# A change to a kernel

A Trainium2 kernel in Tile. Each change is traced through the code before it is run; then its result is given, and at the end why.

## The inputs

From the reference program:

~~~python
kernel_name = 'mk_adj_resnorm_d1_adj_256_054488'
def setup_inputs(seed: int = 0):
    np.random.seed(seed)
    _w = jnp.asarray
    def _rec_inputs():
        import jax
        import jax.numpy as jnp
        _gk = jax.random.key(seed)
        x = -7.109e-05 + 0.9999 * jax.random.normal(jax.random.fold_in(_gk, 1), (8, 2048, 256), jnp.float32)
        _a = jax.random.bernoulli(jax.random.fold_in(_gk, 2), 0.00390625, (2048, 2048))
        _a = jnp.logical_or(_a, jnp.swapaxes(_a, -1, -2))
        _a = jnp.logical_or(_a, jnp.eye(2048, dtype=bool))
        adj = _a.astype(jnp.int32)
        return x, adj
    x, adj = _rec_inputs()
    def _L0_gnn_setup():
        import jax, jax.numpy as jnp
        import numpy as np
        EPS = 1e-05
        def _layernorm(x, g, b):
            mu = jnp.mean(x, axis=-1, keepdims=True)
            var = jnp.mean(jnp.square(x - mu), axis=-1, keepdims=True)
            return (x - mu) * jax.lax.rsqrt(var + EPS) * g + b
        key = jax.random.key(seed)
        ks = jax.random.split(key, 8)
        F, N, C, H = (4096, 64, 256, 8)
        x = jax.random.normal(ks[0], (F, N, C), dtype=jnp.float32)
        adj = jax.random.randint(ks[1], (N, N), 0, 2, dtype=jnp.int32)
        adj = jnp.maximum(adj, jnp.eye(N, dtype=jnp.int32))
        s = 1.0 / np.sqrt(C)
        w_qkv = jax.random.normal(ks[2], (C, 3 * C), dtype=jnp.float32) * s
        w1 = jax.random.normal(ks[3], (C, C), dtype=jnp.float32) * s
        b1 = jnp.zeros((C,), dtype=jnp.float32)
        w2 = jax.random.normal(ks[4], (C, C), dtype=jnp.float32) * s
        b2 = jnp.zeros((C,), dtype=jnp.float32)
        ln1_g = jnp.ones((C,), jnp.float32)
        ln1_b = jnp.zeros((C,), jnp.float32)
        ln2_g = jnp.ones((C,), jnp.float32)
        ln2_b = jnp.zeros((C,), jnp.float32)
        return {'x': x, 'adj': adj, 'w_qkv': w_qkv, 'ln1_g': ln1_g, 'ln1_b': ln1_b, 'ln2_g': ln2_g, 'ln2_b': ln2_b, 'w1': w1, 'b1': b1, 'w2': w2, 'b2': b2}
    _L0_gnn_all = _L0_gnn_setup()
    _L0_gnn_in = {k: v for k, v in _L0_gnn_all.items() if k in ('w_qkv', 'ln1_g', 'ln1_b', 'ln2_g', 'ln2_b', 'w1', 'b1', 'w2', 'b2', )}
    del _L0_gnn_all
    return {
        "x": x,
        "adj": adj,
        "L0_gnn_w_qkv": _L0_gnn_in["w_qkv"],
        "L0_gnn_ln1_g": _L0_gnn_in["ln1_g"],
        "L0_gnn_ln1_b": _L0_gnn_in["ln1_b"],
        "L0_gnn_ln2_g": _L0_gnn_in["ln2_g"],
        "L0_gnn_ln2_b": _L0_gnn_in["ln2_b"],
        "L0_gnn_w1": _L0_gnn_in["w1"],
        "L0_gnn_b1": _L0_gnn_in["b1"],
        "L0_gnn_w2": _L0_gnn_in["w2"],
        "L0_gnn_b2": _L0_gnn_in["b2"],
    }
~~~

## The kernel

This version passes the check below. Parts that the changes do not touch are left out, as marked.

~~~python
import math
from collections import deque
from contextlib import ExitStack
import concourse.bass as bass
import concourse.tile as tile
from concourse import mybir
from concourse._compat import with_exitstack
from concourse.masks import make_identity
F32 = mybir.dt.float32
BF16 = mybir.dt.bfloat16
I32 = mybir.dt.int32
I8 = mybir.dt.int8
F8 = mybir.dt.float8e5
AF = mybir.ActivationFunctionType
ALU = mybir.AluOpType
AX = mybir.AxisListType
P = 128
H = 8
D = 32
CH = 512
EPS = 1e-5
SUM_MIN = 1e-25
SUM_MAX = 1e19
BANK, MORE, WAIT, TURNED, ROOM, INPUTS = -1, -2, -3, -4, -5, -10
STEP, UNIT, TURN, KEPT = 2200, 1024, 1400, 2200
MASKED = -57344.0
CODE = -5.0
BIG = 2.0 ** 64
LOWEST = -3.0e38
def stats(nc, small, t, mhalf):
    st = small.tile([P, nc.vector.BN_STATS_DIM], F32, name="st")
    nc.vector.bn_stats(st, t)
    mv = small.tile([P, nc.vector.BN_AGGR_DIM], F32, name="mv")
    nc.vector.bn_aggr(mv, st)
    rs = small.tile([P, 1], F32, name="rs")
    nc.gpsimd.tensor_scalar(rs, mv[:, 1:2], EPS, 1.0, op0=ALU.add, op1=ALU.mult)
    nc.gpsimd.tensor_tensor(rs, rs, mhalf, ALU.pow)
    return mv, rs
def in_columns(nc, out, lhsT, rhs, start, stop):
    for r in range(0, P, D):
        nc.tensor.matmul(out[r:r + D], lhsT[:, r:r + D], rhs, start=start, stop=stop)
def normalize(nc, dst, t, mv, rs):
    nc.vector.tensor_scalar(dst, t, mv[:, 0:1], rs, op0=ALU.subtract, op1=ALU.mult)
@with_exitstack
def fast_path(ctx, tc, cst, x, adj, out, RS):
    nc = tc.nc
    F, N, C = x.shape
    NCK, TPC, MB = N // CH, CH // P, N // P
    LD = 3
    dp = ctx.enter_context(tc.tile_pool(name="dp", bufs=1, space=bass.MemoryType.DRAM))
    mkp = ctx.enter_context(tc.tile_pool(name="mkp", bufs=MB // 2 + 1))
    ld = ctx.enter_context(tc.tile_pool(name="ld", bufs=LD))
    kp = ctx.enter_context(tc.tile_pool(name="kp", bufs=3 * NCK - 1))
    qp = ctx.enter_context(tc.tile_pool(name="qp", bufs=4))
    vp = ctx.enter_context(tc.tile_pool(name="vp", bufs=3 * NCK - 1))
    pp = ctx.enter_context(tc.tile_pool(name="pp", bufs=12))
    work = ctx.enter_context(tc.tile_pool(name="work", bufs=1))
    yp = ctx.enter_context(tc.tile_pool(name="yp", bufs=2))
    op = ctx.enter_context(tc.tile_pool(name="op", bufs=1))
    small = ctx.enter_context(tc.tile_pool(name="small", bufs=4))
    ps_s = [ctx.enter_context(tc.tile_pool(name=f"ps_s{i}", bufs=1, space=bass.MemoryType.PSUM)) for i in range(3)]
    ps_x = [ctx.enter_context(tc.tile_pool(name=f"ps_x{i}", bufs=1, space=bass.MemoryType.PSUM)) for i in range(2)]
    ctx.enter_context(tc.manual_schedule())
    ident, identb, wqkv, w1s, w2s = cst["ident"], cst["identb"], cst["wqkv"], cst["w1s"], cst["w2s"]
    state = {"pair": 0, "side": None, "turn": 0, "turned": False, "holder": None, "tails": 0, "credit": 0}
    def columns(out, lhsT, rhs, start, stop):
        state["credit"] -= 4 * out.shape[-1]
        in_columns(nc, out, lhsT, rhs, start, stop)
    def transposes(ps, src, ident=ident):
        state["credit"] -= TURN
        for j, s in enumerate(src):
            nc.tensor.transpose(ps[:, j * P:(j + 1) * P], s, ident)
    def score_pair():
        i = state["pair"]
        state["pair"] = (i + 1) % 3
        return ps_s[i].tile([P, 2, CH], F32, name=f"s{i}")
    def bank(dt=F32):
        shape = [P, CH] if dt == F32 else [P, 2, CH]
        if state["side"] is not None:
            i = 1 - state["side"]
            return ps_x[i].tile(shape, dt, name=f"x{i}")
        i = state["turn"]
        state["turn"] = (i + 1) % 5
        pool = ps_s[i] if i < 3 else ps_x[i - 3]
        return pool.tile(shape, dt, name=f"s{i}" if i < 3 else f"x{i - 3}")
    live = [None] * LD
    def take(shape, dt):
        live.pop(0)
        live.append(ld.tile(shape, dt, name="in"))
        return live[-1]
    def give(t):
        live[:] = [None if u is t else u for u in live]
    MD = dp.tile([NCK, MB // 2, P, 2 * CH // 4], I32, name="md")
    MK, MADE, spare = {}, {(qc, b) for qc in range(2) for b in range(MB)}, deque()
    def words(mask):
        return mask.rearrange("p b q -> p (b q)").bitcast(I32)
    def mask_piece(t, qc, k):
        MK[t, qc, k] = mkp.tile([P, 2, CH], F8, name="mask")
        return MK[t, qc, k]
    def mask_blocks(qc, mc, cv, to=None):
        for half in range(2):
            yield BANK
# ... lines 103 to 114 left out
    def mask_job(n):
        while not spare:
            yield 1
        part = spare.popleft()
        qc, b = divmod(n + 2 * MB, MB)
        col = part.bitcast(I32).rearrange("p (j m) -> p j m", j=TPC)
        nc.sync.dma_start(col, adj[qc * CH:(qc + 1) * CH, b * P:(b + 1) * P].rearrange("(j p) m -> p j m", p=P))
        yield 3
        cv = part.bitcast(BF16)[:, 0:CH]
        nc.scalar.copy(cv, part.bitcast(I32))
        yield 1
        yield BANK
        ps = bank(BF16)[:, 0, :]
        state["credit"] -= TURN // 2
        for j in range(TPC):
            nc.tensor.transpose(ps[:, j * P:(j + 1) * P], cv[:, j * P:(j + 1) * P], identb)
        m = part[:, CH // 2:3 * CH // 4].bitcast(F8)
        nc.vector.tensor_scalar(m.bitcast(I8), ps, 0.0, CODE, op0=ALU.is_le, op1=ALU.mult)
        yield 1
        nc.sync.dma_start(MD[qc, b // 2, :, b % 2 * P:(b % 2 + 1) * P], m.bitcast(I32))
        MADE.add((qc, b))
        yield 3
        if n < MB or any(part is u for u in parts[0:2]):
            spare.append(part)
    def load_mask(f, qc, k):
        nc.sync.dma_start(words(mask_piece(f, qc, k)), MD[qc, k])
    QT, KT, V, XT = {}, {}, {}, {}
    XD = [dp.tile([NCK, P, 2, CH], F32, name=f"xd{f}") for f in range(F)]
    def queries(f, c, xT):
        for g in range(2):
            yield from channels(QT, qp, "qT", (f, c, g), xT, g * P)
    def turn_rows(xc, xT):
        for a in range(2):
            yield BANK
            ps = bank()
            transposes(ps, [xc[:, j, a * P:(a + 1) * P] for j in range(TPC)])
            nc.scalar.copy(xT[:, a, :], ps)
    def turn(f, c):
        yield INPUTS - 2
        xc, xT = take([P, TPC, C], F32), take([P, 2, CH], F32)
        nc.sync.dma_start(xc, x[f, c * CH:(c + 1) * CH, :].rearrange("(j p) c -> p j c", p=P))
        yield 5
        yield from turn_rows(xc, xT)
        give(xc)
        yield 1
        nc.sync.dma_start(XD[f][c], xT)
        XT[f, c] = xT
        give(xT)
    def channels(store, pool, name, key, xT, k0):
        yield BANK
        ps = bank()
        for a in range(2):
            if a:
                yield MORE
            columns(ps, wqkv[:, a, k0:k0 + P], xT[:, a, :], start=(a == 0), stop=(a == 1))
        store[key] = pool.tile([P, CH], F32, name=name)
        nc.scalar.copy(store[key], ps)
    def reload(f, c):
        while (f, c) not in XT:
            yield 1
        yield INPUTS - 1
        xT = take([P, 2, CH], F32)
        nc.sync.dma_start(xT, XD[f][c])
        yield 5
        return xT
    def project(f, c, g, xT=None):
        if xT is None:
            xT = yield from reload(f, c)
            while len(KT) < (2 * f + g) * NCK + c:
                yield 1
        yield from channels(KT, kp, "kT", (f, c, g), xT, C + g * P)
        yield BANK
        ps = bank()
        for j in range(TPC):
            if j:
                yield MORE
            for a in range(2):
                columns(ps[:, j * P:(j + 1) * P], xT[:, a, j * P:(j + 1) * P],
                        wqkv[:, a, 2 * C + g * P:2 * C + (g + 1) * P], start=(a == 0), stop=(a == 1))
        v = vp.tile([P, TPC, P], F32, name="v")
        nc.scalar.copy(v, ps.rearrange("p (j c) -> p j c", c=P))
        V[f, c, g] = v
        give(xT)
    PT, O, OT, RC, DT = {}, {}, {}, {}, {}
    def scores(item):
        f, qc, g, mb = item
        pt = PT[item] = pp.tile([P, 4, CH], F32, name="p")
        ps2 = [score_pair() for _ in range(2)]
        for half in (1, 0):
            for j in range(2):
                r = D * (2 * half + j)
                nc.tensor.matmul(ps2[half][:, j, :], KT[f, mb // TPC, g][r:r + D, (mb % TPC) * P:(mb % TPC + 1) * P],
                                 QT[f, qc, g][r:r + D, :], start=True, stop=True)
        for half, ps in enumerate(ps2):
            nc.vector.tensor_tensor(pt[:, 2 * half:2 * half + 2, :], ps,
                                    MK[f, qc, mb // 2][:, mb % 2, None, :].to_broadcast([P, 2, CH]), ALU.add)
    def exponentials(item):
        nc.scalar.activation(PT[item], PT[item], AF.Exp, scale=1.0 / math.sqrt(D))
    LAST = MB - 1
    def values(item):
        f, qc, g, mb = item
        grp = (f, qc, g)
        if mb == 0:
            i = state["side"]
            O[grp] = ps_x[i].tile([P, CH], F32, name=f"x{i}")
        for h in range(4):
            r = D * h
            nc.tensor.matmul(O[grp][r:r + D, :], V[f, mb // TPC, g][:, mb % TPC, r:r + D], PT[item][:, h, :],
                             start=(mb == 0), stop=(mb == LAST))
        if mb == LAST:
            OT[grp] = op.tile([P, CH], F32, name=f"oT{g}")
            nc.scalar.copy(OT[grp], O.pop(grp))
    POOLED = (0, 3, 6, 8, 10, 12, 14)
    MOVED = ((1, 4, 7, 11), (2, 5, 9, 13))
    ALONE = 15
    ENDED = MB - 5
    SUM = 4
    def add_up(item):
        f, qc, g, mb = item
        for chain in MOVED:
            if mb in chain[1:] and not ((f, qc, g) == items[-1][:3] and mb >= ENDED):
                nc.gpsimd.dma_start(PT[f, qc, g, chain[0]], PT.pop(item), accum_op=ALU.add)
        if mb in POOLED[1:] and not ((f, qc, g) == items[-1][:3] and mb >= ENDED):
            first = PT[f, qc, g, POOLED[0]]
            nc.gpsimd.tensor_tensor(first, first, PT.pop(item), ALU.add)
    def norm(t, per=1):
        mv = small.tile([P, TPC, nc.vector.BN_AGGR_DIM], F32, name="mv")
        for j in range(TPC):
            st = small.tile([P, nc.vector.BN_STATS_DIM], F32, name="st")
            nc.vector.bn_stats(st, t[:, j, :])
            nc.vector.bn_aggr(mv[:, j, :], st)
            if j % per == per - 1:
                yield 1
        rs = small.tile([P, TPC], F32, name="rs")
        nc.gpsimd.tensor_scalar(rs, mv[:, :, 1], EPS, 1.0, op0=ALU.add, op1=ALU.mult)
        nc.gpsimd.tensor_tensor(rs, rs, cst["mhalf"], ALU.pow)
        nb = small.tile([P, TPC], F32, name="nb")
        nc.gpsimd.tensor_tensor(nb, mv[:, :, 0], rs, ALU.mult)
        nc.gpsimd.tensor_scalar(nb, nb, -1.0, 1.0, op0=ALU.mult, op1=ALU.mult)
        yield 2
        for j in range(TPC):
            nc.scalar.activation(t[:, j, :], t[:, j, :], AF.Identity, bias=nb[:, j:j + 1], scale=rs[:, j:j + 1])
            if j % per == per - 1:
                yield 1
    def rows(v):
        return v[:, None, :].to_broadcast([P, TPC, C])
    def denominator(f, qc, g, ready):
        grp = (f, qc, g)
        blocks = [ALONE, MOVED[0][0], POOLED[0], MOVED[1][0]]
        late = {2: ready - 1, 3: ready}
        if (f, qc, g) == items[-1][:3]:
            blocks = [POOLED[0], 11, 12, MOVED[0][0], 13, 14, MOVED[1][0], 15]
            late = {n: len(items) - k for n, k in ((2, 2), (3, 1), (4, 1), (5, 0), (6, 0), (7, 0))}
        yield BANK
        ps = bank()
        for n, block in enumerate(blocks):
            if n:
                yield MORE
            while state["now"] < late.get(n, 0):
                yield WAIT
            term = PT.pop((f, qc, g, block))
            state["credit"] -= 4 * CH
            for h in range(4):
                r = D * h
                nc.tensor.matmul(ps[r:r + D, :], cst["halves"][:, g, :], term[:, h, :], start=(n == 0), stop=(n == len(blocks) - 1))
        if g == 0:
            DT[f, qc] = op.tile([P, CH], F32, name="dT")
            nc.scalar.copy(DT[f, qc], ps)
            return
        dT = DT.pop((f, qc))
        nc.vector.tensor_tensor(dT, ps, dT, ALU.add)
        yield 1
        yield BANK
        ps = bank()
        transposes(ps, [dT[:, j::TPC] for j in range(TPC)])
        rc = RC[f, qc] = op.tile([P, TPC, H], F32, name="rc")
        den = ps.rearrange("p (j c) -> p j c", c=P)[:, :, ::D // 2]
        nc.vector.reciprocal(rc, den)
        nc.vector.tensor_tensor(RS[:, 0], RS[:, 0], den, ALU.add)
        nc.vector.tensor_tensor(RS[:, 1], RS[:, 1], den, ALU.min)
        begin = items.index((f, qc, g, LAST)) + SUM + 2
        start(begin, outcome(f, qc) if (f, qc) != (F - 1, NCK - 1) else finish(f, qc), begin)
    def outcome(f, qc):
        yield ROOM
        state["tails"] += 1
        xin = x[f, qc * CH:(qc + 1) * CH, :].rearrange("(p j) c -> p j c", p=P)
        y = yp.tile([P, TPC, C], F32, name="y")
        yield from divide(f, qc, y)
        nc.gpsimd.dma_start(y, xin, accum_op=ALU.add)
        begin = items.index((f, qc, 1, LAST)) + SUM + 2
        if (f, qc) == (F - 1, NCK - 2):
            xb = take([P, TPC, C], F32)
            nc.sync.dma_start(xb, xin)
            start(begin + 8, tail(f, qc, y, xin, 2, xb), begin + 11)
        else:
            start(begin + 10, tail(f, qc, y, xin), begin + 26)
    def divide(f, qc, y):
        rc = RC.pop((f, qc))
        for gg in range(2):
            oT = OT.pop((f, qc, gg))
            yield BANK
            ps = bank()
            transposes(ps, [oT[:, j::TPC] for j in range(TPC)])
            nc.vector.tensor_tensor(y[:, :, gg * P:(gg + 1) * P].rearrange("p j (h d) -> p j h d", d=D),
                                    ps.rearrange("p (j h d) -> p j h d", h=4, d=D),
                                    rc[:, :, gg::2, None].to_broadcast([P, TPC, 4, D]), ALU.mult)
    def tail(f, qc, y, xin, per=1, xb=None):
        yield from norm(y, per)
        yield from feed_forward(y)
        if xb is not None:
            nc.gpsimd.tensor_tensor(xb, xb, rows(cst["be2r"]), ALU.add)
        yield 1
        z = y
        yield from norm(z, per)
        nc.gpsimd.tensor_tensor(z, z, rows(cst["g2r"]), ALU.mult)
        yield 1
        nc.gpsimd.tensor_tensor(z, z, rows(cst["be2r"]) if xb is None else xb, ALU.add)
        yield 1
        if xb is None:
            nc.gpsimd.dma_start(z, xin, accum_op=ALU.add)
            yield 7
        yield from norm(z, per)
        nc.sync.dma_start(out[f, qc * CH:(qc + 1) * CH, :].rearrange("(p j) c -> p j c", p=P), z)
        state["tails"] -= 1
    def half_stats(t):
        mv = small.tile([P, 2, nc.vector.BN_AGGR_DIM], F32, name="mv")
        for j in range(2):
            st = small.tile([P, nc.vector.BN_STATS_DIM], F32, name="st")
            nc.vector.bn_stats(st, t[:, j, :])
            nc.vector.bn_aggr(mv[:, j, :], st)
        rs = small.tile([P, 2], F32, name="rs")
        nc.gpsimd.tensor_scalar(rs, mv[:, :, 1], EPS, 1.0, op0=ALU.add, op1=ALU.mult)
        nc.gpsimd.tensor_tensor(rs, rs, cst["mhalf"][:, 0:2], ALU.pow)
        return mv, rs
    def half_norm(t, mv, rs):
        nb = small.tile([P, 2], F32, name="nb")
        nc.vector.scalar_tensor_tensor(nb, mv[:, :, 0], -1.0, rs, op0=ALU.mult, op1=ALU.mult)
        for j in range(2):
            nc.scalar.activation(t[:, j, :], t[:, j, :], AF.Identity, bias=nb[:, j:j + 1], scale=rs[:, j:j + 1])
    def half_rows(h, y, xr, xb, yT, hT, dst):
        own = slice(2 * h, 2 * h + 2)
        q = slice(2 * h * P, 2 * (h + 1) * P)
        y, xr, xb = y[:, own], xr[:, own], xb[:, own]
        def row2(v):
            return v[:, None, :].to_broadcast([P, 2, C])
        nc.vector.tensor_tensor(y, y, xr, ALU.add)
        if h:
            yield
        found = half_stats(y)
        yield
        half_norm(y, *found)
        nc.gpsimd.tensor_tensor(xr, y, row2(cst["g1r"]), ALU.mult)
        nc.gpsimd.tensor_tensor(xr, xr, row2(cst["be1b2r"]), ALU.add)
        yield
        ps = bank()
        transposes(ps, [y[:, j, a * P:(a + 1) * P] for a in range(2) for j in range(2)])
        for a in range(2):
            nc.scalar.activation(yT[:, a, q], ps[:, a * 2 * P:(a + 1) * 2 * P], AF.Identity,
                                 bias=cst["be1c"][:, a:a + 1], scale=cst["g1c"][:, a:a + 1])
        yield
        ps = bank()
        for d in range(2):
            for a in range(2):
                columns(ps[:, d * 2 * P:(d + 1) * 2 * P], w1s[:, a, d * P:(d + 1) * P], yT[:, a, q], start=(a == 0), stop=(a == 1))
            nc.scalar.activation(hT[:, d, q], ps[:, d * 2 * P:(d + 1) * 2 * P], AF.Relu, bias=cst["b1s"][:, d:d + 1], scale=1.0)
        yield
        ps = bank()
        for j in range(2):
            for d in range(2):
                columns(ps[:, j * C:(j + 1) * C], hT[:, d, (2 * h + j) * P:(2 * h + j + 1) * P], w2s[:, d, :],
                        start=(d == 0), stop=(d == 1))
        z = y
        nc.vector.tensor_tensor(z, ps.rearrange("p (b c) -> p b c", c=C), xr, ALU.add)
        found = half_stats(z)
        yield
        half_norm(z, *found)
        yield
        nc.vector.tensor_tensor(z, z, row2(cst["g2r"]), ALU.mult)
        nc.vector.tensor_tensor(z, z, xb, ALU.add)
        found = half_stats(z)
        yield
        half_norm(z, *found)
        nc.sync.dma_start(dst[:, own], z)
    def finish(f, qc):
        y = yp.tile([P, TPC, C], F32, name="y")
        xr, xb = state["rows"]
        yield from divide(f, qc, y)
        yT, hT = (work.tile([P, 2, CH], F32, name=n) for n in ("turned", "hT"))
        dst = out[f, qc * CH:(qc + 1) * CH, :].rearrange("(p j) c -> p j c", p=P)
        both = [half_rows(h, y, xr, xb, yT, hT, dst) for h in range(2)]
        while both:
            for e in list(both):
                if next(e, both) is both:
                    both.remove(e)
            yield 1
    def feed_forward(y):
        yield TURNED
        state["turned"] = True
        yT = work.tile([P, 2, CH], F32, name="turned")
        for a in range(2):
            yield BANK
            ps = bank()
            transposes(ps, [y[:, j, a * P:(a + 1) * P] for j in range(TPC)])
            nc.scalar.activation(yT[:, a, :], ps, AF.Identity, bias=cst["be1c"][:, a:a + 1], scale=cst["g1c"][:, a:a + 1])
        yield 1
        nc.gpsimd.tensor_tensor(y, y, rows(cst["g1r"]), ALU.mult)
        yield 1
        nc.gpsimd.tensor_tensor(y, y, rows(cst["be1b2r"]), ALU.add)
        hT = work.tile([P, 2, CH], F32, name="hT")
        for d in range(2):
            yield BANK
            ps = bank()
            for a in range(2):
                if a:
                    yield MORE
                columns(ps, w1s[:, a, d * P:(d + 1) * P], yT[:, a, :], start=(a == 0), stop=(a == 1))
            nc.scalar.activation(hT[:, d, :], ps, AF.Relu, bias=cst["b1s"][:, d:d + 1], scale=1.0)
        state["turned"] = False
        yield 1
        z = y
        for jj in range(0, TPC, 2):
            yield BANK
            ps = bank()
            for j in range(jj, jj + 2):
                if j > jj:
                    yield MORE
                for d in range(2):
                    columns(ps[:, (j - jj) * C:(j - jj + 1) * C], hT[:, d, j * P:(j + 1) * P], w2s[:, d, :],
                            start=(d == 0), stop=(d == 1))
            nc.vector.tensor_tensor(z[:, jj:jj + 2, :], ps.rearrange("p (b c) -> p b c", c=C), z[:, jj:jj + 2, :], ALU.add)
    fill = []
    def start(t, gen, due):
        fill.append([t, gen, 1, due])
        fill.sort(key=lambda e: e[3])
    def resume(e, t):
        e[2] = next(e[1], None)
        state["holder"] = e if e[2] in (MORE, WAIT) else None if state["holder"] is e else state["holder"]
        if e[2] is None:
            fill.remove(e)
        elif e[2] > 0:
            e[0] = t + e[2]
    def advance(t, finish=False):
        state["credit"] = min(max(state["credit"], 0) + STEP, KEPT)
        state["now"] = t
        free = not state["holder"]
        def more():
            if state["holder"] and state["holder"][2] == WAIT:
                return False
            due = [e[3] for e in fill if e[2] == BANK and e[0] <= t or e is state["holder"]]
            return finish or state["credit"] >= UNIT or min(due) <= t
        if state["holder"]:
            resume(state["holder"], t)
            while state["holder"] and more():
                resume(state["holder"], t)
        inputs = True
        for e in list(fill):
            while e[2] is not None and e[0] <= t and e is not state["holder"]:
                if e[2] == BANK:
                    if not free or not more():
                        break
                    free = False
                elif e[2] < INPUTS:
                    inputs = inputs and not any(u is not None for u in live[:INPUTS - e[2]])
                    if not inputs:
                        break
                elif e[2] == TURNED and state["turned"] or e[2] == ROOM and state["tails"] == 2:
                    break
                resume(e, t)
            while e is state["holder"] and more():
                resume(e, t)
    items = [(f, qc, g, mb) for f in range(F) for qc in range(NCK) for g in range(2) for mb in range(MB)]
    LEAD = 2
    FRAME = 2 * NCK * MB
    def ask(f, c):
        xT = yield from reload(f, c)
        yield from queries(f, c, xT)
        give(xT)
    NEXT = {1: [(turn, 0)], 2: [(ask, 1)], 20: [(turn, 1)], 34: [(ask, 2)], 40: [(project, 0, 0)], 50: [(turn, 2)],
            60: [(project, 1, 0)], 66: [(ask, 3)], 72: [(turn, 3)], 80: [(project, 2, 0)], 98: [(ask, 0)], 100: [(project, 3, 0)],
            104: [(project, 0, 1)], 108: [(project, 1, 1)], 112: [(project, 2, 1)], 116: [(project, 3, 1)]}
    LATER = {80: [], 100: [(project, 2, 0)], 104: [(project, 3, 0)], 108: [(project, 0, 1)], 112: [(project, 1, 1)],
             116: [(project, 2, 1)], 120: [(project, 3, 1)]}
    def begin():
        todo = deque((qc, c) for qc in range(2) for c in range(NCK))
        rows, cols = [], deque()
        def fetch():
            if todo:
                qc, c = todo.popleft()
                t = pp.tile([P, 4, CH], F32, name="p").bitcast(I32)
                nc.sync.dma_start(t, adj[qc * CH:(qc + 1) * CH, c * CH:(c + 1) * CH].rearrange("(j p) m -> p j m", p=P))
                cols.append((qc, c, t))
        for c in range(NCK):
            rows.append(pp.tile([P, 4, CH], F32, name="p"))
# ... lines 508 to 511 left out
        while cols:
            qc, c, col = cols.popleft()
            if c % 2 == 0:
                two = pp.tile([P, 4, CH], F32, name="p").rearrange("p a q -> p (a q)").bitcast(BF16)
# ... lines 516 to 528 left out
            elif qc == 1:
                yield from project(0, c, 1, xT)
            if qc and c % 2 == 0:
                out4 = take([P, 4, 2, CH], F8)
                give(out4)
            yield from mask_blocks(qc, c, cv, [out4[:, c % 2 * 2 + i] for i in range(2)] if qc else None)
            if (qc, c) == (1, NCK - 1):
                for k in range(LEAD):
                    scores(items[k])
                exponentials(items[0])
    for _ in begin():
        pass
    state["side"] = 0
    n_mask = 0
    both = yp.tile([P, TPC, C], F32, name="y").rearrange("p j c -> p (j c)")
    parts = [kp.tile([P, CH], F32, name="kT"), vp.tile([P, TPC, P], F32, name="v").rearrange("p j c -> p (j c)"),
             both[:, 0:CH], both[:, CH:2 * CH]]
    spare.extend(parts)
    for t, (f, qc, g, mb) in enumerate(items):
        if g == 1 and mb % 2 and (f + 1 < F or qc + 1 < NCK):
            t0 = t
            while not {((qc + 1) % NCK, b) for b in (mb - 1, mb)} <= MADE:
                advance(t0, finish=True)
                t0 += 1
            load_mask(f + (qc + 1) // NCK, (qc + 1) % NCK, mb // 2)
        while n_mask < 2 * MB and t >= 2 + 9 * n_mask // 4:
            start(t, mask_job(n_mask), 3 * MB - 2 + n_mask if n_mask < MB else 4 * MB - 2 + n_mask)
            n_mask += 1
        for what, *which in (NEXT if f else {**NEXT, **LATER}).get(t % FRAME, []):
            to = f if what is ask and which[0] else f + 1
            if to < F:
                at = (0, 0, 0) if what is turn else (which[0], 0, 0) if what is ask else (0, which[1], which[0] * TPC)
                start(t, what(to, *which), t + 3 * MB if what is turn else items.index((to, *at)) - LEAD - 1)
        if t == len(items) - MB // 2:
            xr, xb = state["rows"] = [take([P, TPC, C], F32) for _ in range(2)]
            nc.sync.dma_start(xr, x[f, qc * CH:(qc + 1) * CH, :].rearrange("(p j) c -> p j c", p=P))
        if t == len(items) - 2:
            nc.gpsimd.tensor_tensor(xb, xr, rows(cst["be2r"]), ALU.add)
        if t:
            advance(t)
        if t + 1 < len(items):
            exponentials(items[t + 1])
        if t + LEAD < len(items):
            nf, _, ng, nmb = items[t + LEAD]
            t0 = t
            while (nf, nmb // TPC, ng) not in V:
                advance(t0, finish=True)
                t0 += 1
            scores(items[t + LEAD])
        values(items[t])
        add_up(items[t])
        if mb == LAST and t + 1 < len(items):
            start(t + 2, denominator(f, qc, g, t + SUM), t + SUM + 4)
        if t == len(items) - 3:
            start(t, denominator(f, qc, g, t), t)
    t = len(items)
    state["side"] = None
    while fill:
        t += 1
        advance(t, finish=True)
@with_exitstack
def general_path(ctx, tc, cst, x, adj, out):
    nc = tc.nc
    F, N, C = x.shape
    NT, NCK, TPC = N // P, N // CH, CH // P
    keep = ctx.enter_context(tc.tile_pool(name="gkeep", bufs=1))
    wk = ctx.enter_context(tc.tile_pool(name="gwork", bufs=1))
    small = ctx.enter_context(tc.tile_pool(name="gsmall", bufs=2))
    psp = ctx.enter_context(tc.tile_pool(name="gps", bufs=2, space=bass.MemoryType.PSUM))
    ident = cst["ident"]
    wqkv, w1s, w2s = cst["wqkv"], cst["w1s"], cst["w2s"]
    qsel = keep.tile([P, 2], F32, name="qsel")
    for i in range(4):
        for par in range(2):
            nc.gpsimd.memset(qsel[i * D:(i + 1) * D, par:par + 1], 1.0 / math.sqrt(D) / BIG if i % 2 == par else 0.0)
    KT = keep.tile([P, 2, N], F32, name="gk")
    QT = keep.tile([P, 2, N], F32, name="gq")
    V = keep.tile([P, NT, C], F32, name="gv")
    with tc.For_i(0, F, 1) as f:
        for c in range(NCK):
            xc = wk.tile([P, TPC, C], F32, name="gx")
            nc.sync.dma_start(xc, x[bass.ds(f, 1), c * CH:(c + 1) * CH, :].rearrange("o (j p) c -> p (o j) c", p=P))
            xT = wk.tile([P, 2, CH], F32, name="gxT")
            ps = psp.tile([P, 2, CH], F32, name="g")
            for a in range(2):
                for j in range(TPC):
                    nc.tensor.transpose(ps[:, a, j * P:(j + 1) * P], xc[:, j, a * P:(a + 1) * P], ident)
            nc.scalar.copy(xT, ps)
            for dst, k0 in ((KT, C), (QT, 0)):
                ps = psp.tile([P, 2, CH], F32, name="g")
# ... lines 619 to 623 left out
            ps = psp.tile([P, 2, CH], F32, name="g")
# ... lines 625 to 630 left out
        with tc.For_i(0, N, P) as n0:
            xs = wk.tile([P, C], F32, name="gxs")
            nc.sync.dma_start(xs, x[bass.ds(f, 1), bass.ds(n0, P), :].rearrange("o p c -> p (o c)"))
            ai = wk.tile([P, N], I32, name="gai")
            nc.sync.dma_start(ai, adj[bass.ds(n0, P), :])
            adjs = wk.tile([P, N], F32, name="gadj")
            nc.vector.tensor_scalar(adjs, ai, 0.0, -1.0, op0=ALU.is_le, op1=ALU.mult)
            q = wk.tile([P, 2, P], F32, name="gqn")
            nc.vector.tensor_copy(q, QT[:, :, bass.ds(n0, P)])
            qz = wk.tile([P, 2, 2, P], F32, name="gqz")
            for par in range(2):
                nc.vector.tensor_scalar(qz[:, :, par, :], q, qsel[:, par:par + 1], None, op0=ALU.mult)
            y = wk.tile([P, C], F32, name="gy")
            for h in range(H):
                g, i = divmod(h, 4)
                j, par = divmod(i, 2)
                sm = wk.tile([P, N], F32, name="gsm")
                mx = small.tile([P, NCK], F32, name="gmx")
                for mc in range(NCK):
                    ps = psp.tile([P, CH], F32, name="g")
# ... lines 651 to 655 left out
                nb = small.tile([P, 1], F32, name="gnb")
                nc.vector.tensor_reduce(nb, mx, AX.X, ALU.max, negate=True)
                sums = small.tile([P, 1], F32, name="gsum")
                nc.scalar.activation(sm, sm, AF.Exp, bias=nb, scale=1.0, accum_out=sums)
                rsum = small.tile([P, 1], F32, name="grs")
                nc.vector.reciprocal(rsum, sums)
                o = psp.tile([P, D], F32, name="go")
                for mc in range(NCK):
                    pt = psp.tile([P, TPC, P], F32, name="g")
                    for r in range(TPC):
                        nc.tensor.transpose(pt[:, r, :], sm[:, mc * CH + r * P:mc * CH + (r + 1) * P], ident)
                    pts = wk.tile([P, TPC, P], F32, name="gpt")
# ... lines 668 to 677 left out
            py = psp.tile([P, 2, P], F32, name="g")
            for a in range(2):
                nc.tensor.transpose(py[:, a, :], y[:, a * P:(a + 1) * P], ident)
            yT = wk.tile([P, 2, P], F32, name="gyT")
            nc.scalar.copy(yT, py)
            ph = psp.tile([P, 2, P], F32, name="g")
# ... lines 684 to 686 left out
            hT = wk.tile([P, 2, P], F32, name="ghT")
            for d in range(2):
                nc.scalar.activation(hT[:, d, :], ph[:, d, :], AF.Relu, bias=cst["b1s"][:, d:d + 1], scale=1.0)
            pf = psp.tile([P, C], F32, name="g")
            for d in range(2):
                nc.tensor.matmul(pf, hT[:, d, :], w2s[:, d, :], start=(d == 0), stop=(d == 1))
            z = wk.tile([P, C], F32, name="gz")
# ... lines 694 to 719 left out
):
    nc = tc.nc
    F, N, C = x.shape
    assert C == H * D == 2 * P and N % CH == 0
    NCK, TPC = N // CH, CH // P
    const = ctx.enter_context(tc.tile_pool(name="const", bufs=1))
    cst = {}
    def weight(name, src):
        t = cst[name] = const.tile([P, 2, src.shape[1]], F32, name=name)
        nc.scalar.dma_start(t, src.rearrange("(a p) k -> p a k", p=P))
    def row_of(pool, name, v):
        t = cst[name] = pool.tile([P, C], F32, name=name)
        nc.gpsimd.dma_start(t, bass.AP(tensor=v.tensor, offset=v.offset, ap=[[0, P], [1, C]]))
    def cols_of(name, v):
        t = cst[name] = const.tile([P, 2], F32, name=name)
        nc.gpsimd.dma_start(t, v.rearrange("(a p) -> p a", p=P))
# ... lines 736 to 743 left out
    with tc.tile_pool(name="tmp", bufs=1) as tmp:
        row_of(tmp, "b2r", b2)
        nc.gpsimd.tensor_tensor(cst["be1b2r"], cst["be1b2r"], cst.pop("b2r"), ALU.add)
    cst["ident"] = const.tile([P, P], F32, name="ident")
    make_identity(nc, cst["ident"])
    cst["identb"] = const.tile([P, P], BF16, name="identb")
    nc.vector.tensor_copy(cst["identb"], cst["ident"])
    cst["ones"] = const.tile([P, D], F32, name="ones")
    nc.gpsimd.memset(cst["ones"], 1.0)
    cst["mhalf"] = const.tile([P, TPC], F32, name="mhalf")
    nc.gpsimd.memset(cst["mhalf"], -0.5)
    cst["halves"] = const.tile([P, 2, D], F32, name="halves")
# ... lines 756 to 758 left out
    RS = const.tile([P, 2, TPC, H], F32, name="RS")
# ... lines 760 to 762 left out
    with tc.tile_pool(name="gd", bufs=1) as gd, \
            tc.tile_pool(name="gdp", bufs=1, space=bass.MemoryType.PSUM) as gdp:
        ok = gd.tile([P, 2], F32, name="ok")
# ... lines 766 to 769 left out
        ps = gdp.tile([2, 1], F32, name="okp")
        nc.tensor.matmul(ps, ok, cst["ones"][:, 0:1], start=True, stop=True)
        n_ok = gd.tile([2, 1], F32, name="nok")
        nc.vector.tensor_copy(n_ok, ps)
        ps1 = gdp.tile([1, 1], F32, name="okq")
        nc.tensor.matmul(ps1, n_ok, cst["ones"][0:2, 0:1], start=True, stop=True)
        bad = gd.tile([1, 1], I32, name="bad")
        nc.vector.tensor_scalar(bad, ps1, 2.0 * P, None, op0=ALU.is_lt)
        flag = nc.values_load(bad[0:1, 0:1], min_val=0, max_val=1)
    with tc.If(flag > 0):
        with tc.tile_pool(name="grow", bufs=1) as grow:
# ... lines 781 to 783 left out
_PRE = "L0_gnn_"
_INS = ["x", "adj"] + [_PRE + n for n in ("w_qkv", "ln1_g", "ln1_b", "ln2_g", "ln2_b", "w1", "b1", "w2", "b2")]
_OUTS = [((8, 2048, 256), "float32")]
def kernel(**inputs):
# ... lines 788 to 794 left out
    for name in _INS:
        a = _np.ascontiguousarray(inputs[name])
        arrays[f"in_{name}_dram"] = a
        args.append(nc.dram_tensor(f"in_{name}_dram", a.shape, _mybir.dt.from_np(a.dtype), kind="ExternalInput").ap())
    for i, (shape, dtype) in enumerate(_OUTS):
        dt = _mybir.dt.from_np(_np.dtype(dtype))
        args.append(nc.dram_tensor(f"out_{i}_dram", shape, dt, kind="ExternalOutput").ap())
# ... lines 802 to 806 left out
~~~

## The check

Each version is built for the chip and then run in the instruction-level simulator with its race detector on. The run must end, and the outputs must be finite and agree with the reference within bounds. A version can fail by a data race, a semaphore race, a deadlock, NaN or inf, wrong values, a read of memory that it has not written, or a refusal by the build. The simulator fills memory that was never written with NaN and refuses most reads of bytes that still belong to an earlier tile. Tile gives a tile its slot at its first write; tiles of one tag take their slots in the order in which the code first writes them, while other ready work may be reordered; a deadlock over slots is found when the kernel is built. The race detector takes semaphore waits and drains, with what follows from them, as order. Queue order serves between TensorE's matmuls and transposes, except in the row-tile case below; on another engine it does not order a compute instruction's write after an earlier compute instruction's read, whatever the distance. It also counts as data races, when nothing orders them, two engines on one PSUM bank and 32-partition quadrant, reads included; two matmuls from different row tiles of one tiling mode into one bank and quadrant; and two Pool instructions in which different Q7 cores both read or both write the same 16 partitions, the cores being counted from each operand's start partition. A wait on an engine's compute instruction covers its earlier compute instructions. Most reads of SBUF or PSUM bytes last written under another tensor's name are refused, padding included.

## Change 1, to the kernel above

~~~diff
--- before.py
+++ after.py
@@ -153,7 +153,7 @@
         yield INPUTS - 2
         xc, xT = take([P, TPC, C], F32), take([P, 2, CH], F32)
         nc.sync.dma_start(xc, x[f, c * CH:(c + 1) * CH, :].rearrange("(j p) c -> p j c", p=P))
-        yield 5
+        yield 7
         yield from turn_rows(xc, xT)
         give(xc)
         yield 1
@@ -195,11 +195,28 @@
         nc.scalar.copy(v, ps.rearrange("p (j c) -> p j c", c=P))
         V[f, c, g] = v
         give(xT)
+    ENDING = (F - 1, NCK - 1, 1)
+    HQ = CH // 2
     PT, O, OT, RC, DT = {}, {}, {}, {}, {}
     def scores(item):
         f, qc, g, mb = item
         pt = PT[item] = pp.tile([P, 4, CH], F32, name="p")
         ps2 = [score_pair() for _ in range(2)]
+        if item[:3] == ENDING:
+            h, k = divmod(mb, MB // 2)
+            for b in range(2):
+                m = 2 * k + b
+                for half in (1, 0):
+                    for j in range(2):
+                        r = D * (2 * half + j)
+                        nc.tensor.matmul(ps2[half][:, j, b * HQ:(b + 1) * HQ],
+                                         KT[f, m // TPC, g][r:r + D, (m % TPC) * P:(m % TPC + 1) * P],
+                                         QT[f, qc, g][r:r + D, h * HQ:(h + 1) * HQ], start=True, stop=True)
+            for half, ps in enumerate(ps2):
+                nc.vector.tensor_tensor(pt[:, 2 * half:2 * half + 2, :].rearrange("p a (b q) -> p a b q", b=2),
+                                        ps.rearrange("p a (b q) -> p a b q", b=2),
+                                        MK[f, qc, k][:, None, :, h * HQ:(h + 1) * HQ].to_broadcast([P, 2, 2, HQ]), ALU.add)
+            return
         for half in (1, 0):
             for j in range(2):
                 r = D * (2 * half + j)
@@ -214,6 +231,21 @@
     def values(item):
         f, qc, g, mb = item
         grp = (f, qc, g)
+        if grp == ENDING:
+            h, k = divmod(mb, MB // 2)
+            if k == 0:
+                O[grp] = ps_x[state["side"]].tile([P, CH], F32, name=f"x{state['side']}")
+            for b in range(2):
+                m = 2 * k + b
+                for i in range(4):
+                    r = D * i
+                    nc.tensor.matmul(O[grp][r:r + D, 0:HQ], V[f, m // TPC, g][:, m % TPC, r:r + D], PT[item][:, i, b * HQ:(b + 1) * HQ],
+                                     start=(m == 0), stop=(m == LAST))
+            if k == MB // 2 - 1:
+                if h == 0:
+                    OT[grp] = op.tile([P, CH], F32, name=f"oT{g}")
+                nc.scalar.copy(OT[grp][:, h * HQ:(h + 1) * HQ], O.pop(grp)[:, 0:HQ])
+            return
         if mb == 0:
             i = state["side"]
             O[grp] = ps_x[i].tile([P, CH], F32, name=f"x{i}")
@@ -227,16 +259,24 @@
     POOLED = (0, 3, 6, 8, 10, 12, 14)
     MOVED = ((1, 4, 7, 11), (2, 5, 9, 13))
     ALONE = 15
-    ENDED = MB - 5
     SUM = 4
     def add_up(item):
         f, qc, g, mb = item
+        if item[:3] == ENDING:
+            h = mb // (MB // 2) * (MB // 2)
+            if mb - h in (2, 4):
+                first = PT[f, qc, g, h]
+                nc.gpsimd.tensor_tensor(first, first, PT.pop(item), ALU.add)
+            elif mb - h == 3:
+                nc.gpsimd.dma_start(PT[f, qc, g, h + 1], PT.pop(item), accum_op=ALU.add)
+            return
         for chain in MOVED:
-            if mb in chain[1:] and not ((f, qc, g) == items[-1][:3] and mb >= ENDED):
+            if mb in chain[1:]:
                 nc.gpsimd.dma_start(PT[f, qc, g, chain[0]], PT.pop(item), accum_op=ALU.add)
-        if mb in POOLED[1:] and not ((f, qc, g) == items[-1][:3] and mb >= ENDED):
+        if mb in POOLED[1:]:
             first = PT[f, qc, g, POOLED[0]]
             nc.gpsimd.tensor_tensor(first, first, PT.pop(item), ALU.add)
+    CALM = (15, 0, 1)
     def norm(t, per=1):
         mv = small.tile([P, TPC, nc.vector.BN_AGGR_DIM], F32, name="mv")
         for j in range(TPC):
@@ -262,9 +302,6 @@
         grp = (f, qc, g)
         blocks = [ALONE, MOVED[0][0], POOLED[0], MOVED[1][0]]
         late = {2: ready - 1, 3: ready}
-        if (f, qc, g) == items[-1][:3]:
-            blocks = [POOLED[0], 11, 12, MOVED[0][0], 13, 14, MOVED[1][0], 15]
-            late = {n: len(items) - k for n, k in ((2, 2), (3, 1), (4, 1), (5, 0), (6, 0), (7, 0))}
         yield BANK
         ps = bank()
         for n, block in enumerate(blocks):
@@ -293,19 +330,25 @@
         nc.vector.tensor_tensor(RS[:, 0], RS[:, 0], den, ALU.add)
         nc.vector.tensor_tensor(RS[:, 1], RS[:, 1], den, ALU.min)
         begin = items.index((f, qc, g, LAST)) + SUM + 2
-        start(begin, outcome(f, qc) if (f, qc) != (F - 1, NCK - 1) else finish(f, qc), begin)
+        start(begin, outcome(f, qc), begin)
     def outcome(f, qc):
         yield ROOM
         state["tails"] += 1
         xin = x[f, qc * CH:(qc + 1) * CH, :].rearrange("(p j) c -> p j c", p=P)
         y = yp.tile([P, TPC, C], F32, name="y")
-        yield from divide(f, qc, y)
-        nc.gpsimd.dma_start(y, xin, accum_op=ALU.add)
         begin = items.index((f, qc, 1, LAST)) + SUM + 2
         if (f, qc) == (F - 1, NCK - 2):
             xb = take([P, TPC, C], F32)
             nc.sync.dma_start(xb, xin)
-            start(begin + 8, tail(f, qc, y, xin, 2, xb), begin + 11)
+            yield from divide(f, qc, y)
+            yield 1
+            nc.vector.tensor_tensor(y, y, xb, ALU.add)
+            start(begin + 3, tail(f, qc, y, xin, 2, xb), begin + 18)
+            return
+        yield from divide(f, qc, y)
+        nc.gpsimd.dma_start(y, xin, accum_op=ALU.add)
+        if f == F - 1:
+            start(begin + 7, tail(f, qc, y, xin, 2), begin + 18)
         else:
             start(begin + 10, tail(f, qc, y, xin), begin + 26)
     def divide(f, qc, y):
@@ -325,7 +368,9 @@
             nc.gpsimd.tensor_tensor(xb, xb, rows(cst["be2r"]), ALU.add)
         yield 1
         z = y
-        yield from norm(z, per)
+        yield from norm(z, per if per == 1 else TPC)
+        while xb is None and f == F - 1 and state["now"] % MB not in CALM:
+            yield 1
         nc.gpsimd.tensor_tensor(z, z, rows(cst["g2r"]), ALU.mult)
         yield 1
         nc.gpsimd.tensor_tensor(z, z, rows(cst["be2r"]) if xb is None else xb, ALU.add)
@@ -351,62 +396,99 @@
         nc.vector.scalar_tensor_tensor(nb, mv[:, :, 0], -1.0, rs, op0=ALU.mult, op1=ALU.mult)
         for j in range(2):
             nc.scalar.activation(t[:, j, :], t[:, j, :], AF.Identity, bias=nb[:, j:j + 1], scale=rs[:, j:j + 1])
-    def half_rows(h, y, xr, xb, yT, hT, dst):
-        own = slice(2 * h, 2 * h + 2)
-        q = slice(2 * h * P, 2 * (h + 1) * P)
-        y, xr, xb = y[:, own], xr[:, own], xb[:, own]
+    def closing(h):
+        f, qc, g = ENDING
+        own, part, t0 = slice(2 * h, 2 * h + 2), slice(h * HQ, (h + 1) * HQ), len(items) - MB // 2 * (2 - h)
+        terms = [(5, 6), (1, 7), (0, 7), (6, 8), (7, 8)]
+        dst = out[f, qc * CH + h * HQ:qc * CH + (h + 1) * HQ, :].rearrange("(p j) c -> p j c", p=P)
         def row2(v):
             return v[:, None, :].to_broadcast([P, 2, C])
+        yield BANK
+        ps = bank()
+        for n, (block, when) in enumerate(terms):
+            if n:
+                yield MORE
+            while state["now"] < t0 + when:
+                yield WAIT
+            term = PT.pop((*ENDING, block + h * MB // 2))
+            state["credit"] -= 4 * CH
+            for b in range(2):
+                for i in range(4):
+                    r = D * i
+                    nc.tensor.matmul(ps[r:r + D, 0:HQ], cst["halves"][:, g, :], term[:, i, b * HQ:(b + 1) * HQ],
+                                     start=(n + b == 0), stop=(n + b == len(terms)))
+        dT = DT[f, qc]
+        nc.vector.tensor_tensor(dT[:, part], ps[:, 0:HQ], dT[:, part], ALU.add)
+        if h == 0:
+            state["y"] = yp.tile([P, TPC, C], F32, name="y")
+            state["ff"] = [work.tile([P, 2, CH], F32, name=n) for n in ("turned", "hT")]
+        y, (yT, hT) = state["y"][:, own], state["ff"]
+        xr, xb = (t[:, own] for t in state["rows"])
+        def turned_sums():
+            ps = bank()
+            transposes(ps, [dT[:, part][:, j::2] for j in range(2)])
+            den = ps[:, 0:HQ].rearrange("p (j c) -> p j c", c=P)[:, :, ::D // 2]
+            rc = op.tile([P, 2, H], F32, name="rc")
+            nc.vector.reciprocal(rc, den)
+            return rc, den
+        def count(den):
+            nc.vector.tensor_tensor(RS[:, 0, own], RS[:, 0, own], den, ALU.add)
+            nc.vector.tensor_tensor(RS[:, 1, own], RS[:, 1, own], den, ALU.min)
+        yield 1
+        if h == 0:
+            yield BANK
+            rc, den = turned_sums()
+            count(den)
+        yield BANK
+        po = bank()
+        transposes(po, [OT[f, qc, gg][:, part][:, j::2] for gg in range(2) for j in range(2)])
+        if h:
+            rc, den = turned_sums()
+        for gg in range(2):
+            nc.vector.tensor_tensor(y[:, :, gg * P:(gg + 1) * P].rearrange("p j (h d) -> p j h d", d=D),
+                                    po[:, gg * HQ:(gg + 1) * HQ].rearrange("p (j h d) -> p j h d", h=4, d=D),
+                                    rc[:, :, gg::2, None].to_broadcast([P, 2, 4, D]), ALU.mult)
         nc.vector.tensor_tensor(y, y, xr, ALU.add)
+        found = half_stats(y)
         if h:
-            yield
-        found = half_stats(y)
-        yield
+            count(den)
+        yield 1
         half_norm(y, *found)
         nc.gpsimd.tensor_tensor(xr, y, row2(cst["g1r"]), ALU.mult)
         nc.gpsimd.tensor_tensor(xr, xr, row2(cst["be1b2r"]), ALU.add)
-        yield
+        yield BANK
         ps = bank()
         transposes(ps, [y[:, j, a * P:(a + 1) * P] for a in range(2) for j in range(2)])
         for a in range(2):
-            nc.scalar.activation(yT[:, a, q], ps[:, a * 2 * P:(a + 1) * 2 * P], AF.Identity,
+            nc.scalar.activation(yT[:, a, part], ps[:, a * HQ:(a + 1) * HQ], AF.Identity,
                                  bias=cst["be1c"][:, a:a + 1], scale=cst["g1c"][:, a:a + 1])
-        yield
-        ps = bank()
+        yield 1
         for d in range(2):
+            yield BANK
+            ps = bank()
             for a in range(2):
-                columns(ps[:, d * 2 * P:(d + 1) * 2 * P], w1s[:, a, d * P:(d + 1) * P], yT[:, a, q], start=(a == 0), stop=(a == 1))
-            nc.scalar.activation(hT[:, d, q], ps[:, d * 2 * P:(d + 1) * 2 * P], AF.Relu, bias=cst["b1s"][:, d:d + 1], scale=1.0)
-        yield
+                columns(ps[:, 0:HQ], w1s[:, a, d * P:(d + 1) * P], yT[:, a, part], start=(a == 0), stop=(a == 1))
+            nc.scalar.activation(hT[:, d, part], ps[:, 0:HQ], AF.Relu, bias=cst["b1s"][:, d:d + 1], scale=1.0)
+        yield 1
+        yield BANK
         ps = bank()
         for j in range(2):
+            if j:
+                yield MORE
             for d in range(2):
-                columns(ps[:, j * C:(j + 1) * C], hT[:, d, (2 * h + j) * P:(2 * h + j + 1) * P], w2s[:, d, :],
-                        start=(d == 0), stop=(d == 1))
+                columns(ps[:, j * C:(j + 1) * C], hT[:, d, part][:, j * P:(j + 1) * P], w2s[:, d, :], start=(d == 0), stop=(d == 1))
         z = y
         nc.vector.tensor_tensor(z, ps.rearrange("p (b c) -> p b c", c=C), xr, ALU.add)
         found = half_stats(z)
-        yield
+        yield 1
         half_norm(z, *found)
-        yield
+        yield 1
         nc.vector.tensor_tensor(z, z, row2(cst["g2r"]), ALU.mult)
         nc.vector.tensor_tensor(z, z, xb, ALU.add)
         found = half_stats(z)
-        yield
+        yield 1
         half_norm(z, *found)
-        nc.sync.dma_start(dst[:, own], z)
-    def finish(f, qc):
-        y = yp.tile([P, TPC, C], F32, name="y")
-        xr, xb = state["rows"]
-        yield from divide(f, qc, y)
-        yT, hT = (work.tile([P, 2, CH], F32, name=n) for n in ("turned", "hT"))
-        dst = out[f, qc * CH:(qc + 1) * CH, :].rearrange("(p j) c -> p j c", p=P)
-        both = [half_rows(h, y, xr, xb, yT, hT, dst) for h in range(2)]
-        while both:
-            for e in list(both):
-                if next(e, both) is both:
-                    both.remove(e)
-            yield 1
+        nc.sync.dma_start(dst, z)
     def feed_forward(y):
         yield TURNED
         state["turned"] = True
@@ -559,10 +641,11 @@
             if to < F:
                 at = (0, 0, 0) if what is turn else (which[0], 0, 0) if what is ask else (0, which[1], which[0] * TPC)
                 start(t, what(to, *which), t + 3 * MB if what is turn else items.index((to, *at)) - LEAD - 1)
-        if t == len(items) - MB // 2:
+        if t == len(items) - MB:
             xr, xb = state["rows"] = [take([P, TPC, C], F32) for _ in range(2)]
-            nc.sync.dma_start(xr, x[f, qc * CH:(qc + 1) * CH, :].rearrange("(p j) c -> p j c", p=P))
-        if t == len(items) - 2:
+            nc.sync.dma_start(xr.rearrange("p (h j) c -> p h j c", h=2),
+                              x[f, qc * CH:(qc + 1) * CH, :].rearrange("(h p j) c -> p h j c", h=2, p=P))
+        if t == len(items) - MB + 6:
             nc.gpsimd.tensor_tensor(xb, xr, rows(cst["be2r"]), ALU.add)
         if t:
             advance(t)
@@ -579,8 +662,9 @@
         add_up(items[t])
         if mb == LAST and t + 1 < len(items):
             start(t + 2, denominator(f, qc, g, t + SUM), t + SUM + 4)
-        if t == len(items) - 3:
-            start(t, denominator(f, qc, g, t), t)
+        for h in range(2):
+            if t == len(items) - MB // 2 * (2 - h) + 4:
+                start(t + 1, closing(h), len(items) + h)
     t = len(items)
     state["side"] = None
     while fill:
~~~

### Trace

1. Hunks in order.
 - `turn`: the wait after the x load goes from 5 to 7.
 - `scores`: a branch for `ENDING` = (7,3,1) splits the 16 items into two query halves of 256 columns, two key blocks per item (tags `p`, `s0..s2`).
 - `values`: the same split; O (tag `x0`) is made twice, `oT1` is filled by halves.
 - `add_up`: new pairing for ENDING, `ENDED` removed, `CALM` added.
 - `denominator`: its ending branch is removed.
 - `outcome`: (7,2) adds x on Vector from `xb`; the tails of (7,0) and (7,1) start at begin+7.
 - `tail`: coarser second norm and a CALM wait.
 - `half_rows`/`finish` become `closing(h)` (tags `rc`, `y`, `turned`, `hT`, `x1`).
 - Main loop: `rows` is taken at len-16 in (h p j) layout, `xb` made at len-10, `closing` started at the fifth item of each half.

2. `yield 7` only delays `turn_rows`. Consumers poll `while (f, c) not in XT`, and the input gate reads `live`. No fixed step reads XT, so this closes.

3. Scores, mb=0: h=0, k=0, m=0,1. mb=7: m=14,15. mb=8: h=1, m=0,1. mb=15: m=14,15. Do different row tiles meet in one bank? `ps2[half][:, j, ...]` gives each (half, j) its own 2 KiB bank, and r=32(2·half+j) is fixed for it; b=0 and b=1 come from the same row tile. The second `start=True` clears the bank's bits, not its data, as the Trainium skill's PSUM page states, and nothing accumulates there. Both 256-column pieces survive.

4. The wait `(nf, nmb // TPC, ng) not in V` now looks at too low a chunk: mb=2 uses m=4,5. However all of V and KT (7,*,1) were already needed by (7,0,1), 96 items earlier, and no later project allocates `kT` or `v`, as `to < F` fails. The masks of (7,3) are eight tiles loaded during (7,2,1), mkp has nine slots, and no load follows. The operand `[P,2,2,256]` has three free dims, like the one in `divide`.

5. Values: `start=(m == 0)`, `stop=(m == LAST)` per column tile, each in its own quadrant. Only columns 0:256 are written and only those are copied. The second O takes slot x0 after the copy at k=7, which is already traced. Column order b·256+q matches what `scores` wrote.

6. Sums: per half, block 0 gathers 2 and 4, block 1 gathers 3, and 5, 6, 7 stay. `terms` pops 5, 1, 0, 6, 7: all eight blocks once. Block 7 is popped at now ≥ t0+8, after values at t0+7. In `start=(n + b == 0)` only the first pair is true; `n + b == 5` is true only for n=4, b=1. The group is well formed.

7. Schedule in frame 7, counted from 0, ENDING being 112..127. Tail (7,1), begin=69: norm from 76, TURNED at 82, with the (7,2,0) denominator holding the bank through 84; turned at 85 and 86; d at 88 and 89; jj at 90 and 91; norm at 92, 93, 95; at 96, 96%16=0 is in CALM. DMA at 98, last norm from 105, output at 111. Even missing CALM would resume at 111 and end about 126.

8. Tail (7,2): `outcome` at 102, divide at 102 and 103, add at 104, tail at 105. Turned at 111 and 112; d=0 over 117 and 118; d=1 at 119; jj=0 at 120; jj=2 at 121. It sorts ahead of denominator (7,3,0), due 119 as well, because it was inserted earlier. But that denominator asks for the bank at 113, when the tail does not; it runs at 113 to 116 and writes `DT`. `closing(0)`, due 128, follows the tail in `fill` and takes its bank at 122, its five terms through 126.

9. Is DT there when `closing` reads `DT[f, qc]`? Yes: 116 before 126. It is no longer popped, and both halves use disjoint columns.

10. Could `p` run out of its 12 slots? At t=119, scores(121) makes: first half 0,1,5,6,7, second half 0 and 1, in all 7. The four denominator blocks went away at 113 to 116, one a step, in `advance` before the next scores. Later there are at most 5+5. It fits.

11. Could `closing`'s `y` (yp, two slots) wait for a tail traced later on Vector? Its first write is in the po step, at 129. Tail (7,1) ended at 111; in the late case it would end at 126. Tail (7,2) holds the other slot. One slot is free.

12. `closing` bypasses TURNED for `turned` and `hT` (one slot each). Tail (7,2) makes its last reads of them at 119 and 121; `closing(0)` first writes `turned` at 129 or after. No later feed_forward exists. Both halves share the tiles by disjoint columns.

13. `rc` has one slot: `closing(0)` makes it at 127 and uses it at 129. `closing(1)` needs a bank and sorts behind `closing(0)`, and its `turned_sums` needs now ≥ 128. There `po` and the inner bank are both live, but `state["side"]` is None by then and the rotation gives neighbouring pools, so they differ. In h=0 `count(den)` finishes with x1 before `po`.

14. `ld` has three slots: xb of (7,2), xr written at 112, the rows xb at 118. The last `ask` is finished before (7,3), so every slot has its releases traced. xb reads xr at 118, before the Pool product overwrites xr.

15. Layout: query h·256+2p+j. `dT[:, part][:, j::2]` gives 128 columns; x and `dst` use (h p j) and (p j) with the same rows. `po` columns gg·256+j·128 match the divide's read. `oT1` and `dT` are fully written. The column slices of yT and hT are written by the same half before its matmuls.

16. `small` tags have four slots; a `found` pair is held for one step by each closing and one set by the tail, so three at most. Pool operands start at partition 0, with no cross-core sharing. Left-out `begin`, `mask_job` and the guard's reads of RS are not touched; RS still receives all eight (j, head) sums of this chunk, by halves.

17. Weighing: the riskiest new access is `closing(0)`'s early first write of `y`, with `turned` beside it, ahead of the tails; it closes by `start(begin + 7, tail(f, qc, y, xin, 2), begin + 18)` with CALM and the due order, which trace the releases first. No place fails, so the forecast is a pass, with slot deadlock as the remaining doubt.

Verdict before the run: it passes the check (chance of passing: 80 in 100).

### Result

The version passed the check. It also gave the right result on a Trainium2 chip.

## Why change 1 passed

A near version failed with a data race:

~~~text
PsumBankConflict: PSUM bank conflict (core 0): PE WRITE(s1_26782) and the earlier PE WRITE(s1_26782) both use PSUM bank 2, partitions 0-31, and nothing orders them: the earlier instruction is PE instruction #14941 and engine PE is only synchronized with PE instructions through #14936. PSUM collision: two Tensor Engine matmuls from different row tiles (stationary operands at SBUF partitions 32 and 0, tiling mode 32x128) write the same PSUM bank quadrant (partitions 0-127 and 0-127) without ordering. The PE array runs different row tiles of one tiling mode concurrently; on trn2 this is NRT error 1004 (PSUM_COLLISION) at 4 or more fp32 columns per matmul and silently wrong sums at 1-2 columns.
[cut]
~~~

From that version to this one (the hunks that bear on the fault; 4 others are left out):

~~~diff
--- before.py
+++ after.py
@@ -207,15 +205,16 @@
         if item[:3] == ENDING:
             h, k = divmod(mb, MB // 2)
-            views = [ps.rearrange("p a (b q) -> p (a b) q", b=2) for ps in ps2]
-            for first in (0, 1):
-                for b in (1, 0):
-                    for a in range(2):
-                        i = 2 * a + (first + b) % 2
-                        r, m = D * i, 2 * k + b
-                        nc.tensor.matmul(views[b][:, i, :], KT[f, m // TPC, g][r:r + D, (m % TPC) * P:(m % TPC + 1) * P],
+            for b in range(2):
+                m = 2 * k + b
+                for half in (1, 0):
+                    for j in range(2):
+                        r = D * (2 * half + j)
+                        nc.tensor.matmul(ps2[half][:, j, b * HQ:(b + 1) * HQ],
+                                         KT[f, m // TPC, g][r:r + D, (m % TPC) * P:(m % TPC + 1) * P],
                                          QT[f, qc, g][r:r + D, h * HQ:(h + 1) * HQ], start=True, stop=True)
-            for b in range(2):
-                nc.vector.tensor_tensor(parted(pt)[:, b], views[b],
-                                        MK[f, qc, k][:, b, None, h * HQ:(h + 1) * HQ].to_broadcast([P, 4, HQ]), ALU.add)
+            for half, ps in enumerate(ps2):
+                nc.vector.tensor_tensor(pt[:, 2 * half:2 * half + 2, :].rearrange("p a (b q) -> p a b q", b=2),
+                                        ps.rearrange("p a (b q) -> p a b q", b=2),
+                                        MK[f, qc, k][:, None, :, h * HQ:(h + 1) * HQ].to_broadcast([P, 2, 2, HQ]), ALU.add)
             return
         for half in (1, 0):
~~~

In the `ENDING` branch of `scores`, 32-row matmuls from four row tiles write four PSUM banks, each twice per item. The line that keeps this right is `nc.tensor.matmul(ps2[half][:, j, b * HQ:(b + 1) * HQ],` with `r = D * (2 * half + j)`. Each `[:, j, :]` of a `[P, 2, CH]` F32 tile is one 2 KiB bank, and both key blocks `b` reach it from the same row tile, in different columns. The unsplit loop gives each row tile its own bank too.

The near version wrote `views[b][:, i, :]` with `r = D * i`. In that view i=0 and i=1 are the halves of one bank, so rows 0 and 32 share it; i=2 and i=3 (rows 64 and 96) share the other. Its first matmul is i=1 into `views[1]`, its fifth i=0 into the same bank. The message names row tiles 32 and 0 on bank 2; #14941 with order known through #14936 fits first and fifth, so that pair is likely.

The deciding rule is on the PSUM page of the Trainium skill and in the message: different row tiles of one tiling mode may not write one bank and quadrant unordered, and TensorE queue order does not cover it. The three matmuls between did not help. The message and the page both give error 1004 for this on the chip; the near version on a chip: not run.

The trace in hindsight. Step 3 decided it: it asked whether different row tiles meet in one bank and closed that with a fixed `r` per (half, j), which the near version's message bears out. Step 16 is false in "all eight (j, head) sums": four j times `H` = 8 heads makes 32, 16 per half. Step 17 called the first write of `y` the riskiest access; the run evidence points to the banks of step 3. The pass settles the slot-deadlock doubt for the build. Step 16 set aside the left-out lines of `begin` and the guard, and `mask_job`, which it lists with them although that function is printed in full; the verdict did not rest on them.

To carry over. When matmuls with 32-row operands are split or repacked, list for every PSUM bank the start partitions of the operands that write it; two row tiles of one tiling mode in a bank and quadrant need an order other than the TensorE queue.
